# A change to a kernel

A Trainium2 kernel in raw Bass. Each change is traced through the code before it is run; then its result is given, and at the end why.

## The inputs

From the reference program:

~~~python
kernel_name = 'mk_perceiver_d1_seqx_r4_5b818a'
~~~

The reference program's inputs, by name, type and shape:

~~~text
x: float32 [2, 256, 256]
ctx_1024: float32 [2, 4096, 256]
L0_xattn_w_q: float32 [256, 1024]
L0_xattn_w_k: float32 [256, 1024]
L0_xattn_w_v: float32 [256, 1024]
L0_xattn_w_o: float32 [1024, 256]
L0_attn_wq: float32 [256, 256]
L0_attn_wk: float32 [256, 256]
L0_attn_wv: float32 [256, 256]
L0_attn_wo: float32 [256, 256]
L0_ffn_Wg: float32 [256, 8]
L0_ffn_bg: float32 [8]
L0_ffn_W1: float32 [8, 256, 256]
L0_ffn_b1: float32 [8, 256]
L0_ffn_W2: float32 [8, 256, 256]
L0_ffn_b2: float32 [8, 256]
~~~

## The kernel

This version passes the check below. Parts that the changes do not touch are left out, as marked.

~~~python
import math
from contextlib import ExitStack
import concourse.bass as bass
from concourse import mybir
FP32 = mybir.dt.float32
FP16 = mybir.dt.float16
BF16 = mybir.dt.bfloat16
ALU = mybir.AluOpType
ACT = mybir.ActivationFunctionType
AX = mybir.AxisListType
P = 128
B, TQ, TK, D = 2, 256, 4096, 256
T = B * TQ
NT = T // P
NC = D // P
# ... lines 16 to 18 left out
ORDER = tuple((hp, b) for b in range(B) for hp in range(3)) + tuple((i // 2, i % 2) for i in range(6, STEPS - 6)) + tuple(
    (hp, b) for b in range(B) for hp in range(HP - 3, HP))
DONE0 = STEPS - 3
FIRST1 = 3
SLOTS = TK // P
KCH = TK // 512
CS = 512 // P
# ... lines 26 to 31 stand in the diff
ES = 256.0
IQ = 11
DV = 7
# ... lines 35 to 37 left out
SCORE_BANKS = ((0, 1), (3, 4))
ACC = 2
FREE = 3
PK = 4
PV = 5
MX = 6
SIDE = 7
PERIODS = SLOTS // 4
PAIRS_A_STEP = SLOTS // 2
EARLY = 0
BY_PE = 4
TURNED = ((2, 3), (0, 1))
SECOND_Q, SECOND_K = 2, 3
LOWS = (4, 2, 3, 5, 6, 7)
BY_BANK = 2
SPLIT_AT = {g: (KCH + EARLY + g // 2, g % 2) for g in range(2 * (KCH - EARLY))}
NAT = 8
LEAD = 4
OT_IN, Y_IN, SPLIT_V_IN, SPLIT_K_IN, Q_IN = 1, 2, 3, 4, 6
TURN_IN = {3: 0, 4: 1, 5: 2, 6: 3}
VARIANCE_IN, ROOT_IN, NORMALISED_IN, XT_IN = 3, 4, 5, 7
# ... lines 59 to 71 left out
XN_BANKS, GATE_BANKS, BEST_BANKS, SUM_BANKS = (2, 4), (3, 5), (3, 7), (0, 6)
# ... lines 73 to 76 left out
AVERAGE_AFTER = {4: (0, None), 6: (1, 0), 8: (2, 1), 9: (3, 2), 11: (None, 3)}
# ... lines 78 to 82 left out
UNIT_BANKS = ((6, 3), (0, 2))
NU = 2 * KCH
NP = 8
NX = 4
# ... lines 87 to 90 left out
def perceiver(nc, x, ctx, wq, wk, wv, wo, aq, ak, av, ao, gw, gb, w1, b1, w2, b2, out):
# ... lines 92 to 94 left out
    def sem(name):
        return stack.enter_context(nc.semaphore(name))
    with stack:
        ps = stack.enter_context(nc.psum_tensor("ps", [P, 8, 512], FP32))
        ctx_hi = sb("ctx_hi", [P, B, KCH, NC, 512], FP16)
        ctx_lo = sb("ctx_lo", [P, B, KCH, NC, 512], FP16)
# ... lines 101 to 117 left out
        xnT = sb("xnT", [P, NC, T])
# ... lines 119 to 138 left out
        raw1 = [m[:, 1, :, :, :].rearrange("p u c k -> p (u c k)").bitcast(FP32)
                .rearrange("p (u t d) -> p u t d", u=KCH, d=D) for m in (ctx_hi, ctx_lo)]
        p_raw = probs[:, 0:NX, :, :]
        p_hi = probs[:, NX:NP, :, :].rearrange("p n h q -> p (n h q)").bitcast(FP16) \
            .rearrange("p (n h q) -> p n h q", n=NP, h=2)
        p_lo = psums[:, :, :, :, :].rearrange("p b k h q -> p (b k h q)").bitcast(FP16) \
            .rearrange("p (n h q) -> p n h q", n=NP, h=2)
        copies = psums[:, :, :, :, :].rearrange("p b k h q -> p b k (h q)")
        nat = spare[:, :].bitcast(FP16).rearrange("p (n i w) -> p n i w", n=NAT, i=2)
        hi32 = ctx_hi[:, :, :, :, :].rearrange("p b u c k -> p (b u c k)").bitcast(FP32)
        lo32 = ctx_lo[:, :, :, :, :].rearrange("p b u c k -> p (b u c k)").bitcast(FP32)
        w1_p, w2_p = (m.bitcast(FP16).rearrange("p (i e c n) -> p i e c n", i=2, e=E, c=NC)
# ... lines 151 to 157 stand in the diff
        v32 = v_sb[:, :, :, :, :].rearrange("p n s h d -> p (n s h d)").bitcast(FP32)
        rqk = wqk_raw[:, :, :, :, :].rearrange("p b i c n -> p (b i c n)").bitcast(BF16) \
            .rearrange("p (i g t) -> p i g t", i=2, g=4)
        rq, rk = rqk[:, 0, :, :], rqk[:, 1, :, :]
        square = lo32[:, 1024:2048].rearrange("p (n t) -> p n t", n=4)
# ... lines 163 to 167 left out
        ratio = [k32[:, 0:2048].rearrange("p (k w) -> p k w", k=2),
                 k32[:, 2048:4096].rearrange("p (k w) -> p k w", k=2),
                 halves[:, 0, :, :],
                 lo32[:, 4096:6144].rearrange("p (k w) -> p k w", k=2),
                 v32[:, 0:2048].rearrange("p (k w) -> p k w", k=2),
                 halves[:, 1, :, :],
                 lo32[:, 6144:8192].rearrange("p (k w) -> p k w", k=2),
# ... lines 175 to 177 left out
        o_T = lo32[:, 1536:2048].rearrange("p (n q) -> p n q", n=2)
# ... lines 179 to 215 left out
        s_xc = sem("s_xc")
        s_tn = sem("s_tn")
        s_hc = sem("s_hc")
        s_lc = sem("s_lc")
# ... lines 220 to 271 left out
        s_tc = sem("s_tc")
        s_vec = sem("s_vec")
# ... lines 274 to 279 stand in the diff
        s_sq = sem("s_sq")
        s_nm = sem("s_nm")
# ... lines 282 to 310 left out
        def at_least(eng, semaphore, count):
            if not (isinstance(count, int) and count <= 0):
                eng.wait_ge(semaphore, count)
# ... lines 314 to 331 left out
        def split_context_high(act, i, halves=(0, 1)):
            b, u = divmod(i, KCH)
            if b == 0:
                act.wait_ge(s_ctx[u], 16)
            else:
                act.wait_ge(s_raw[u], 32)
            if i >= NAT + BY_PE:
                act.wait_ge(s_dh[i % NAT], 16)
            parts = raw_parts(i)
            for raw, tiles in [parts[h] for h in halves if h < len(parts)]:
                last = nc.scalar.activation(nat_part(i, 0, tiles), raw, ACT.Copy)
            if 1 in halves:
                last.then_inc(s_th, 1)
            else:
                last.then_inc(s_t2, 1)
        def split_context_low(eng, ops, i, halves=(0, 1)):
            if 1 in halves:
                eng.wait_ge(s_th, i - BY_PE + 1)
# ... lines 350 to 368 left out
        def row_bank(i, b):
            return ROW_BANKS[i % len(ROW_BANKS)] if b else PV
# ... lines 371 to 392 left out
        def tail_constants(pool):
# ... lines 394 to 399 left out
            for base, step, mult in ((0, -32, 1), (15, 32, -1)):
                done += 1
                pool.wait_ge(s_tc, done)
                nc.gpsimd.affine_select(out=head_rows[:, :], in_=head_rows[:, :],
                                        compare_op=ALU.is_ge, fill=0.0, base=base,
                                        pattern=[[step, 4]], channel_multiplier=mult) \
                    .then_inc(s_tc, 1)
            pool.wait_ge(s_tc, done + 1)
            for i, r in enumerate((16, 17)):
# ... lines 409 to 415 left out
            for e in range(E):
                i = nc.gpsimd.memset(rank[:, :, e], float(E - e))
# ... lines 418 to 426 stand in the diff
            for w, part in enumerate(parts):
                rows = slice(64 * w, 64 * w + 64)
                pool.wait_ge(s_tc, TC + 1 + 2 * product + w)
                nc.gpsimd.tensor_copy(
                    place[rows, part, :, :].rearrange("p g (j n) -> p g j n", j=4)
# ... lines 432 to 434 left out
        def tail_pool(pool):
            pool.wait_ge(s_pv, STEPS * SLOTS)
            for t in range(NT):
                nc.gpsimd.memset(vx[:, t, :, SD:SD + 1], 1.0)
                i = nc.gpsimd.memset(vx[:, t, :, SD + 1:32], 0.0)
# ... lines 440 to 444 left out
            for i in range(B * LAST):
                pool.wait_ge(s_hh, i + 1)
                nc.gpsimd.tensor_tensor(hid_p[:, i % 4, 1, :], hid_m[:, i % 4, :],
                                        hid_p[:, i % 4, 0, :], ALU.subtract).then_inc(s_hl, 1)
        def turn_weights(pe, w):
            if w == 0:
                pe.wait_ge(s_aw, 4 * 16)
# ... lines 452 to 457 stand in the diff
                                      a_raw[:, w, t, c * P:(c + 1) * P], ident[:, :])
            mm.then_inc(s_at, 1)
        def take_turned(act, w):
            act.wait_ge(s_at, w + 1)
            if w < 2:
# ... lines 463 to 474 stand in the diff
            pe.wait_ge(s_ln, (2 + b) * LN)
            for c in range(NC):
                for t in range(2):
                    mm = pe.transpose(ps[:, PV, (2 * c + t) * P:(2 * c + t + 1) * P],
                                      xn[:, 2 * b + t, c * P:(c + 1) * P], ident[:, :])
# ... lines 480 to 485 stand in the diff
        def qk(pe, i, b):
            w, g = divmod(i, 4)
# ... lines 488 to 506 stand in the diff
            pe.wait_ge(s_sq, 8 * b + i + 1)
            pe.matmul(ps[:, row_bank(i, b), 0:TQ], sel[:, w, :], square_of(i, b),
# ... lines 509 to 544 left out
        def distances(pe, m, b, g, kt, jj):
# ... lines 546 to 557 left out
            for i, (k_part, q_part) in enumerate(((0, 0), (0, 1), (1, 0))):
                for j in (2 * jj, 2 * jj + 1):
                    rows, bank = slice(32 * j, 32 * j + 32), UNIT_BANKS[b][jj] + j % 2
                    pe.matmul(ps[:, bank, 0:TQ], qkx[rows, 1, k_part, g, keys],
                              qkx[rows, 0, q_part, g, queries], start=(i == 0), stop=(i == 2))
            for j in (2 * jj, 2 * jj + 1):
                rows, bank = slice(32 * j, 32 * j + 32), UNIT_BANKS[b][jj] + j % 2
# ... lines 565 to 567 left out
        def tail_pe(pe, turn_last, last_output):
# ... lines 569 to 577 left out
            def project_output(b):
                pe.wait_ge(s_xc, NC + B + 2 * b + 1)
# ... lines 580 to 588 left out
            def logits(b):
                pe.wait_ge(s_xc, NC + B + 2 * b + 2)
# ... lines 591 to 597 left out
            def values(b):
                pe.wait_ge(s_xc, NC + b + 1)
# ... lines 600 to 604 left out
            pe.wait_ge(s_ac, 4)
# ... lines 606 to 638 left out
            for u, (m, gg, b, g, kt, jj) in enumerate(attn_units()[16:]):
                distances(pe, m, b, g, kt, jj)
                summed, turned = AVERAGE_AFTER.get(u, (None, None))
# ... lines 642 to 745 left out
        def split_experts_high(act, k):
# ... lines 747 to 752 left out
            nc.scalar.activation(high, raw, ACT.Copy, scale=ES).then_inc(s_eh, 1)
# ... lines 754 to 758 left out
        def squares(act, i, b):
# ... lines 760 to 762 left out
            nc.scalar.activation(square_of(i, b), ps[:, row_bank(i, b), 0:TQ], ACT.Square,
                                 scale=(1.0, 0.5)[i // 4]) \
# ... lines 765 to 776 left out
        def take_placed(act, b, g):
# ... lines 778 to 780 left out
            nc.scalar.activation(rq[:, g, :], ps[:, PLACE_BANKS[b][g % 2][0], 0:TQ],
                                 ACT.Copy).then_inc(s_pq, 1)
        def tail_act(act, take_turned_output):
            def take_values(b):
                act.wait_ge(s_vp, 2 * b + 2)
                for t in (2 * b, 2 * b + 1):
                    nc.scalar.activation(vx[:, t, :, 0:SD],
                                         ps[:, t, 0:D].rearrange("p (h d) -> p h d", d=SD),
                                         ACT.Copy).then_inc(s_vx, 1)
# ... lines 790 to 810 left out
            def weights(gg):
                act.wait_ge(s_lg, gg + 1)
                nc.scalar.activation(ratio[gg], ratio[gg], ACT.Exp, scale=-2.0).then_inc(s_wt, 1)
# ... lines 814 to 827 left out
            def take_average(gg):
# ... lines 829 to 831 left out
                nc.scalar.activation(o_T[:, gg % 2, :], ps[:, 4 + gg % 2, 0:TQ], ACT.Copy).then_inc(s_oe, 1)
            def take_turned(n, b, bank):
                act.wait_ge(s_xt, NC + B + n)
                nc.scalar.activation(xnT[:, :, b * TQ:(b + 1) * TQ],
                                     ps[:, bank, :].rearrange("p (c t) -> p c t", c=NC), ACT.Copy) \
                    .then_inc(s_xc, 1)
# ... lines 838 to 878 left out
            for k in range(B * LAST + 1):
# ... lines 880 to 888 left out
                if k >= 1:
# ... lines 890 to 892 left out
                    nc.scalar.activation(hid_p[:, (k - 1) % 4, 0, :], hid_m[:, (k - 1) % 4, :],
                                         ACT.Copy).then_inc(s_hh, 1)
# ... lines 895 to 900 left out
        def row_vectors(dve):
# ... lines 902 to 917 left out
            sign, value, first, temp = (rvec[:, i:i + 1] for i in range(6, 10))
            nc.vector.tensor_tensor(first, r0, r1, ALU.add)
            link(nc.vector.tensor_tensor(temp, r2, r3, ALU.add))
            nc.vector.tensor_scalar(value, rk_, 1e6, rq_, ALU.mult, ALU.add).then_inc(s_vec, 1)
# ... lines 922 to 929 left out
        def low_rows(dve, i, b):
# ... lines 931 to 933 left out
            nc.vector.scalar_tensor_tensor(
                qkx[:, w, 1, g, tokens], ps[:, row_bank(i, b), 0:TQ], vecs[:, 1 - w:2 - w],
                qkx[:, w, 0, g, tokens], ALU.add, ALU.subtract).then_inc(s_lx, 1)
# ... lines 937 to 965 left out
        def ratios(dve, m, gg, b, kt, jj):
# ... lines 967 to 978 left out
            part = head_part(gg, kt, slice(2 * jj, 2 * jj + 2)).rearrange("p (h q) -> p h q", h=2)
            nc.vector.tensor_scalar(part, pair[:, :, 0:TQ], 0.0, None, ALU.max).then_inc(s_rt, 1)
            dve.wait_ge(s_rt, 2 * m + 1)
            nc.vector.scalar_tensor_tensor(part, pair[:, :, TQ:2 * TQ], 1e6, part,
                                           ALU.min, ALU.mult).then_inc(s_rt, 1)
        def tail_dve(dve, variance, normalised):
# ... lines 985 to 990 left out
            def take_turned(n, b, bank):
                dve.wait_ge(s_xt, NC + B + n)
                nc.vector.tensor_copy(xnT[:, :, b * TQ:(b + 1) * TQ],
                                      ps[:, bank, :].rearrange("p (c t) -> p c t", c=NC)).then_inc(s_xc, 1)
            def take_normalised(b):
                dve.wait_ge(s_xt, NC + B + 2 * b + 2)
                turned = ps[:, XN_BANKS[b], :].rearrange("p (c t) -> p c t", c=NC)
                cols = slice(b * TQ, (b + 1) * TQ)
                nc.vector.tensor_copy(xnT_p[:, 0, :, cols], turned).then_inc(s_xh, 1)
                take_turned(2 * b + 2, b, XN_BANKS[b])
                dve.wait_ge(s_xh, b + 1)
                nc.vector.tensor_tensor(xnT_p[:, 1, :, cols], turned, xnT_p[:, 0, :, cols],
# ... lines 1003 to 1008 stand in the diff
                inverses(dve, 1, k)
            for g in range(4):
# ... lines 1011 to 1016 left out
            def normalise(b):
                dve.wait_ge(s_ot, 4 * (b + 1))
                o = ps[:, 6:8, :].rearrange("p t (h d) -> p t h d", h=SH)
                for t in range(2):
                    i = nc.vector.reciprocal(orec[:, b, t, :], o[:, t, :, SD])
                i.then_inc(s_dv, 1)
                dve.wait_ge(s_dv, DV + b + 1)
                for t in range(2):
                    i = nc.vector.tensor_tensor(
                        xn[:, 2 * b + t, :].rearrange("p (h d) -> p h d", h=SH), o[:, t, :, 0:SD],
                        orec[:, b, t, :].unsqueeze(2).to_broadcast([P, SH, SD]), ALU.mult)
                i.then_inc(s_on2, 1)
            for u, (m, gg, b, g, kt, jj) in enumerate(attn_units()[16:]):
# ... lines 1030 to 1069 left out
            def masked(k):
# ... lines 1071 to 1075 left out
                nc.vector.tensor_tensor(hid_m[:, k % 4, :], hid[:, k % 4, :],
                                        ps[:, MASK_BANKS[k // NC % E], 0:TQ],
                                        ALU.mult).then_inc(s_hm, 1)
            def add_experts(b):
                dve.wait_ge(s_yo, LAST * (b + 1))
                nc.vector.scalar_tensor_tensor(
                    x_sb[:, 2 * b:2 * b + 2, :].rearrange("p t c -> p (t c)"), ps[:, SUM_BANKS[b], :],
                    1.0 / ES, x_sb[:, 2 * b:2 * b + 2, :].rearrange("p t c -> p (t c)"),
                    ALU.mult, ALU.add).then_inc(s_x1, 1)
# ... lines 1085 to 1107 left out
        def _(sp):
# ... lines 1109 to 1127 left out
            def load_context(u):
                for i in range(2):
                    to = last_raw[:, 2 * i:2 * i + 2, :] if u == KCH - 1 else raw1[i][:, u + 1, :, :]
                    first = 4 * (u % 2) + 2 * i
                    sp.dma_start(to, chunks[1, u // 2, :, first:first + 2, :]).then_inc(s_raw[u], 16)
            def turn_context(i, low):
                b, u = divmod(i, KCH)
                def low_done(i):
                    if i < KCH + EARLY:
                        sp.wait_ge(s_tl, i - BY_PE + 1)
# ... lines 1138 to 1141 left out
                else:
                    sp.wait_ge(s_th, i - BY_PE + 1)
# ... lines 1144 to 1157 left out
            def step(n):
# ... lines 1159 to 1168 left out
                if n == DONE0:
                    sp.wait_ge(s_v, DONE0 * KCH)
# ... lines 1171 to 1189 left out
        def _(pe):
# ... lines 1191 to 1197 left out
            def project_q(n, par, b):
                at_least(pe, s_vl, (n - 2) * KCH + Q_IN + 1)
                pe.wait_ge(s_wqk[par], load_count(n, par, 32))
                for c in range(NC):
                    mm = pe.matmul(ps[:, q_bank(n), 0:TQ], wqk_raw[:, par, 0, c, :],
                                   xnT[:, c, b * TQ:(b + 1) * TQ],
                                   start=(c == 0), stop=(c == NC - 1))
                mm.then_inc(s_q, 1)
            def project_k(j, n, par, b, bank):
                if j == 0:
                    pe.wait_ge(s_wkl, n + 1)
                if n == FIRST1:
                    pe.wait_ge(s_dh[j], 32 if j >= BY_PE else 16)
                    pe.wait_ge(s_dl[j], 32 if j >= BY_PE else 16)
                keys = slice(512 * j, 512 * (j + 1))
                for c in range(NC):
                    for i, (w, y) in enumerate(((wk_hi, ctx_hi), (wk_hi, ctx_lo), (wk_lo, ctx_hi))):
                        mm = pe.matmul(ps[:, bank, :], w[:, par, c, :], y[:, b, j, c, :],
                                       start=(c == 0 and i == 0), stop=(c == 1 and i == 2))
                mm.then_inc(s_k, 1)
            def turn_first(j):
                pe.wait_ge(s_ctx[j], 16)
                if j >= 2:
                    if j == 2:
                        pe.wait_ge(s_lc, 1)
                    else:
                        pe.wait_ge(s_hc, j)
                for c in range(NC):
                    for t in range(CS):
                        mm = pe.transpose(ps[:, TURNED[j == 1][c], t * P:(t + 1) * P],
                                          first_context(j)[0][:, t, c * P:(c + 1) * P], ident[:, :])
                mm.then_inc(s_tn, 1)
            def project_first_k(j, part):
                bank = (PV, PK)[j % 2]
                if part == 0:
                    at_least(pe, s_kl, j - 1)
                    if j == 0:
                        pe.wait_ge(s_wkl, 1)
                    if j < BY_PE:
                        pe.wait_ge(s_hc, j + 1)
                    else:
                        pe.wait_ge(s_dh[j], 16)
                    for w in (wk_hi, wk_lo):
                        for c in range(NC):
                            pe.matmul(ps[:, bank, :], w[:, 0, c, :], ctx_hi[:, 0, j, c, :],
                                      start=(w is wk_hi and c == 0), stop=False)
                    return
                if j < BY_PE:
                    pe.wait_ge(s_lc, j + 1)
                else:
                    pe.wait_ge(s_dl[j], 16)
                for c in range(NC):
                    mm = pe.matmul(ps[:, bank, :], wk_hi[:, 0, c, :], ctx_lo[:, 0, j, c, :],
# ... lines 1251 to 1256 left out
            def project_v(j, n, par, b, bank, halves=(0, 1)):
                if j == 0 and 0 in halves:
                    pe.wait_ge(s_wvl, n + 1)
                for t in [2 * half + i for half in halves for i in range(2)]:
                    toks = slice(t * P, (t + 1) * P)
                    k = 0
                    for c in range(NC):
                        for y, w in ((ctx_hi, wv_hi), (ctx_hi, wv_lo), (ctx_lo, wv_hi)):
                            mm = pe.matmul(ps[:, bank, t * P:(t + 1) * P], y[:, b, j, c, toks],
# ... lines 1266 to 1269 left out
            def maxima(u, n, par):
                j, t = divmod(u, 2)
                pe.wait_ge(s_kh, n * KCH + j + 1)
                if u == 0:
                    pe.wait_ge(s_qh, n + 1)
                if n:
                    pe.wait_ge(s_red, n * NU + u)
                else:
                    at_least(pe, s_red, u - 1)
                if (n, u) == (0, 0):
                    pe.wait_ge(s_ql, 1)
                if n and t == 0:
# ... lines 1282 to 1287 stand in the diff
                    pe.wait_ge(s_ya, STEPS - 2)
                bank = MX if n or t == 0 else SCORE_BANKS[0][0]
                for h in range(2):
                    rows = slice(64 * h, 64 * h + 64)
                    mm = pe.matmul(ps[:, bank + 1 - h, :], q_hi[rows, n % 3, t * P:(t + 1) * P],
                                   k_p[rows, par, 0, 512 * j:512 * (j + 1)], start=True, stop=True)
                mm.then_inc(s_mx, 1)
            def max_rows(n):
                pe.wait_ge(s_mn, n + 1)
                for t in range(2):
                    mm = pe.transpose(ps[:, SIDE, t * P:(t + 1) * P], m_neg[:, t, :], ident[:, :])
# ... lines 1299 to 1329 left out
            def scores(n, pair, par):
                for k in range(2):
                    s = 2 * pair + k
                    keys, cols = slice(s * P, (s + 1) * P), slice(k * TQ, (k + 1) * TQ)
                    for i, (k_part, q_part) in enumerate(((0, q_hi), (0, q_lo), (1, q_hi))):
# ... lines 1335 to 1346 left out
            def values_bank_free(n, q):
                at_least(pe, s_vl, n * KCH + q)
# ... lines 1349 to 1353 left out
                    pe.wait_ge(s_ya, n)
                if n + 2 < STEPS and q == Q_IN + 1:
# ... lines 1356 to 1361 stand in the diff
                    pe.wait_ge(s_lx, 8)
            def pv(g, s, n):
                pe.wait_ge(s_lo, g + 1)
                if s == 0:
                    at_least(pe, s_or, n)
# ... lines 1367 to 1386 left out
            def step(n):
                par, b, first = n % 2, ORDER[n][1], n == 0
                for q in range(PERIODS):
                    at_least(pe, s_exp, 4 * (n * PERIODS + q))
                    if q == 0:
                        scores_begin(n)
                    maxima(2 * q, n + 1, 1 - par)
                    shifts(n, (2 * q,))
                    scores(n, 2 * q, par)
                    shifts(n, (2 * q + 1,))
                    scores(n, 2 * q + 1, par)
                    maxima(2 * q + 1, n + 1, 1 - par)
                    values_bank_free(n, q)
                    project_v(q, n, par, b, PV)
                    m, j = divmod((n + 1) * KCH + q + 1, KCH)
                    if m < STEPS:
# ... lines 1403 to 1407 left out
                    if n == DONE0 and q in TURN_IN:
                        pe.wait_ge(s_red, (n + 1) * NU + 2 * q + 2)
                        turn_weights(pe, TURN_IN[q])
# ... lines 1411 to 1419 left out
                    if n == DONE0 + 1:
# ... lines 1421 to 1430 left out
            def last_step(n):
# ... lines 1432 to 1446 left out
                for pair in range(PAIRS_A_STEP):
# ... lines 1448 to 1454 left out
                    if pair in VALUES_AT:
                        j, parts = VALUES_AT[pair]
                        values_bank_free(n, j)
                        project_v(j, n, par, b, PV, parts)
# ... lines 1459 to 1465 left out
            pe.wait_ge(s_xc, NC)
            project_q(0, 0, 0)
            project_first_k(0, 1)
            turn_first(2)
            maxima(0, 0, 0)
            pe.wait_ge(s_lc, BY_BANK)
            maxima(1, 0, 0)
            pe.wait_ge(s_const, 5)
            for j in range(KCH):
                if j + 1 < KCH:
                    for part in range(2):
                        project_first_k(j + 1, part)
                if j + 3 < BY_PE:
                    turn_first(j + 3)
                if BY_PE <= j < KCH - 1:
# ... lines 1481 to 1483 left out
                maxima(2 * j, 0, 0)
# ... lines 1485 to 1487 left out
                maxima(2 * j + 1, 0, 0)
# ... lines 1489 to 1497 left out
        def _(act):
            def split_k(n, par):
                act.wait_ge(s_wqk[par], load_count(n, par, 32))
                at_least(act, s_k, (n - 1) * KCH)
                nc.scalar.activation(wk_hi[:, par, :, :], wqk_raw[:, par, 1, :, :], ACT.Copy,
                                     scale=WS).then_inc(s_wkh, 1)
            def split_v(n, par):
                act.wait_ge(s_wv[par], load_count(n, par, 16))
                at_least(act, s_v, (n - 1) * KCH)
                nc.scalar.activation(wv_hi[:, par, :, :], wv_raw[:, par, :, :], ACT.Copy,
                                     scale=WS).then_inc(s_wvh, 1)
            def take_q(n):
                act.wait_ge(s_q, n + 1)
                nc.scalar.activation(q_hi[:, n % 3, :], ps[:, q_bank(n), 0:TQ], ACT.Copy) \
                    .then_inc(s_qh, 1)
            def take_k(j, n, par, bank):
                act.wait_ge(s_k, n * KCH + j + 1)
                nc.scalar.activation(k_p[:, par, 0, 512 * j:512 * (j + 1)], ps[:, bank, :], ACT.Copy) \
                    .then_inc(s_kh, 1)
            def take_v(j, n, bank):
                act.wait_ge(s_v, n * KCH + j + 1)
                at_least(act, s_pv, n * SLOTS + CS * (j - NV + 1))
                nc.scalar.activation(v_sb[:, j % NV, :, :, XD:2 * XD],
                                     ps[:, bank, :].rearrange("p (t h d) -> p t h d", t=CS, h=2),
                                     ACT.Copy).then_inc(s_vc, 1)
            def take_turned_output(n):
                act.wait_ge(s_tt, n + 1)
                at_least(act, s_yx, n)
                nc.scalar.activation(o_turn[:, :], ps[:, out_bank(n), 0:TQ], ACT.Copy).then_inc(s_te, 1)
            def take_max(n):
                act.wait_ge(s_mt, n + 1)
                nc.scalar.activation(m_row[:, n % 2, :], ps[:, SIDE, 0:TQ], ACT.Copy, scale=1.0 / MS) \
                    .then_inc(s_mr, 1)
            def turned_first(j):
                act.wait_ge(s_tn, j + 1)
                turned = ps[:, TURNED[j == 1][0]:TURNED[j == 1][0] + 2, :]
                high_part = nc.scalar.activation(ctx_hi[:, 0, j, :, :], turned, ACT.Copy)
                if j < BY_BANK:
                    high_part.then_inc(s_hc, 1)
                    return
                nc.scalar.activation(copies[:, j % 2, :, :], turned, ACT.Copy).then_inc(s_hc, 1)
            def take_low_k(j):
                act.wait_ge(s_kn, j - BY_PE + 1)
                if j == BY_PE:
                    act.wait_ge(s_kl, BY_PE)
                nc.scalar.activation(k_p[:, 0, 1, 512 * j:512 * (j + 1)], ps[:, (PV, PK)[j % 2], :], ACT.Copy) \
                    .then_inc(s_kl, 1)
            def exponentials(n, pair):
                done = n * PAIRS_A_STEP + pair
                act.wait_ge(s_sc, done + 1)
                at_least(act, s_lo, 2 * done - NX + 2)
                s, first = 2 * pair % NX, score_bank(n, pair, 0)
                nc.scalar.activation(p_raw[:, s:s + 2, :, :].rearrange("p k h q -> p h k q"),
                                     ps[:, first:first + 2, :].rearrange("p h (k q) -> p h k q", k=2),
                                     ACT.Exp, scale=XSCALE).then_inc(s_exp, 2)
            def high(n, s):
                g = n * SLOTS + s
                act.wait_ge(s_exp, 2 * (g // 2) + 2)
                at_least(act, s_pv, g - NP + 1)
                nc.scalar.activation(p_hi[:, s % NP, :, :], p_raw[:, s % NX, :, :], ACT.Copy) \
                    .then_inc(s_ah, 1)
            def step(n):
                par, first = n % 2, n == 0
# ... lines 1561 to 1597 left out
            def last_step(n):
# ... lines 1599 to 1605 left out
                for pair in range(PAIRS_A_STEP):
# ... lines 1607 to 1610 left out
                    if pair in VALUES_AT and 1 in VALUES_AT[pair][1]:
                        take_v(VALUES_AT[pair][0], n, PV)
# ... lines 1613 to 1616 left out
            nc.scalar.activation(ge[:, 0, 0:1], var[:, 0:1], ACT.Exp, scale=0.0)
            split_k(0, 0)
            turned_first(0)
            act.wait_ge(s_xt, NC)
            for c in range(NC):
                nc.scalar.activation(xnT[:, c, :], ps[:, MX + c, :], ACT.Copy).then_inc(s_xc, 1)
            turned_first(1)
            split_context_high(act, BY_PE)
            take_q(0)
            for j in range(KCH):
                take_k(j, 0, 0, (PV, PK)[j % 2])
                if j + 2 < BY_PE:
                    turned_first(j + 2)
                if 1 <= j < BY_PE:
                    split_context_high(act, BY_PE + j)
                if j > BY_PE:
                    take_low_k(j - 1)
                if j == 3:
                    split_v(0, 0)
                if j == 4:
# ... lines 1637 to 1646 left out
        def _(dve):
# ... lines 1648 to 1659 left out
            def normalised(i, tiles):
# ... lines 1661 to 1664 left out
                ln_link(nc.vector.tensor_tensor(nw, r, r, ALU.mult), LN * i + 5)
                ln_link(nc.vector.tensor_tensor(nw, nw, v, ALU.mult), LN * i + 6)
                ln_link(nc.vector.tensor_scalar(nw, nw, -0.5, 1.5, ALU.mult, ALU.add), LN * i + 7)
                ln_link(nc.vector.tensor_tensor(r, r, nw, ALU.mult), LN * i + 8)
                for t in range(NT)[tiles]:
                    last = nc.vector.tensor_scalar(xn[:, t, :], x_sb[:, t, :], mv[:, t, 0:1],
                                                   rstd[:, t:t + 1], ALU.subtract, ALU.mult)
                last.then_inc(s_ln, 1)
            def layernorm(i, tiles):
                variance(i, tiles)
                normalised(i, tiles)
            def low_of_turned(j):
                dve.wait_ge(s_hc, j + 1)
                bank = TURNED[j == 1][0]
                nc.vector.tensor_tensor(ctx_lo[:, 0, j, :, :], ps[:, bank:bank + 2, :], ctx_hi[:, 0, j, :, :],
                                        ALU.subtract).then_inc(s_lc, 1)
            def low_part(lo, raw, hi):
                return nc.vector.scalar_tensor_tensor(
                    lo.rearrange("p c n -> p (c n)"), raw.rearrange("p c n -> p (c n)"), WS,
                    hi.rearrange("p c n -> p (c n)"), ALU.mult, ALU.subtract)
            def split_k(n, par):
                dve.wait_ge(s_wkh, n + 1)
                low_part(wk_lo[:, par, :, :], wqk_raw[:, par, 1, :, :], wk_hi[:, par, :, :]) \
                    .then_inc(s_wkl, 1)
            def split_v(n, par):
                dve.wait_ge(s_wvh, n + 1)
                low_part(wv_lo[:, par, :, :], wv_raw[:, par, :, :], wv_hi[:, par, :, :]) \
                    .then_inc(s_wvl, 1)
            def take_q(n):
                dve.wait_ge(s_qh, n + 1)
                nc.vector.tensor_tensor(q_lo[:, n % 3, :], ps[:, q_bank(n), 0:TQ], q_hi[:, n % 3, :],
                                        ALU.subtract).then_inc(s_ql, 1)
            def take_k(j, n, par, bank):
                keys = slice(512 * j, 512 * (j + 1))
                dve.wait_ge(s_kh, n * KCH + j + 1)
                nc.vector.tensor_tensor(k_p[:, par, 1, keys], ps[:, bank, :], k_p[:, par, 0, keys],
                                        ALU.subtract).then_inc(s_kl, 1)
            def maxima(u, n):
                j, t = divmod(u, 2)
                dve.wait_ge(s_mx, n * NU + u + 1)
                if u == 0:
                    at_least(dve, s_mn, n)
                bank = MX if n or t == 0 else SCORE_BANKS[0][0]
                nc.vector.tensor_reduce(m_part[:, j, t, :], ps[:, bank:bank + 2, :], AX.X, ALU.max) \
                    .then_inc(s_red, 1)
# ... lines 1710 to 1716 left out
            def take_v(j, n, bank):
                dve.wait_ge(s_vc, n * KCH + j + 1)
                chunk = v_sb[:, j % NV, :, :, :]
                nc.vector.tensor_tensor(chunk[:, :, :, 0:XD],
                                        ps[:, bank, :].rearrange("p (t h d) -> p t h d", t=CS, h=2),
                                        chunk[:, :, :, XD:2 * XD], ALU.subtract).then_inc(s_vl, 1)
# ... lines 1723 to 1749 left out
            def step(n):
                par, first = n % 2, n == 0
                for q in range(PERIODS):
# ... lines 1753 to 1758 left out
                    maxima(2 * q + 1, n + 1)
                    if q == PERIODS - 1:
                        take_max(n + 1)
                    if q == OT_IN and not first:
                        normalise(n - 1)
                    split_p(n * SLOTS + 4 * q + 1, 4 * q + 1)
                    if q == SPLIT_V_IN:
                        split_v(n + 1, 1 - par)
                    if q == SPLIT_K_IN and n + 2 < STEPS:
                        split_k(n + 2, par)
                    take_v(q, n, PV)
# ... lines 1770 to 1774 left out
                    if q == 0 and not first:
                        take_output(n - 1, n * SLOTS - 1)
                    if q == Y_IN and not first:
                        add_output(n - 1, ORDER[n - 1][1])
                    if q == Q_IN and n + 2 < STEPS:
                        take_q(n + 2)
# ... lines 1781 to 1786 stand in the diff
                    if n == DONE0 and q == NORMALISED_IN:
                        normalised(1, slice(0, 2))
                    if n == DONE0 + 1 and q in W1_IN:
                        split_experts_low(dve, W1_IN[q])
            def last_step(n):
# ... lines 1792 to 1810 left out
                for pair in range(PAIRS_A_STEP):
# ... lines 1812 to 1815 left out
                    if pair in VALUES_AT and 1 in VALUES_AT[pair][1]:
                        take_v(VALUES_AT[pair][0], n, PV)
# ... lines 1818 to 1821 left out
            dve.wait_ge(s_mz, 2)
            dve.wait_ge(s_x, 16)
            variance(0, slice(0, NT))
            normalised(0, slice(0, NT))
            split_k(0, 0)
            for j in range(BY_BANK):
                low_of_turned(j)
            take_q(0)
            take_k(0, 0, 0, PV)
            for j in range(KCH):
                maxima(2 * j, 0)
                if j == 4:
                    split_k(1, 1)
                if 1 <= j < BY_PE - 1:
                    take_k(j + 1, 0, 0, (PV, PK)[(j + 1) % 2])
                maxima(2 * j + 1, 0)
                if j == 0:
                    take_k(1, 0, 0, PK)
            take_max(0)
            split_v(0, 0)
            take_k(0, 1, 1, SECOND_K)
            take_q(1)
            for n in range(STEPS - 1):
                step(n)
            last_step(STEPS - 1)
# ... lines 1847 to 1852 left out
        def _(pool):
# ... lines 1854 to 1861 left out
            nc.gpsimd.tensor_scalar(minus[:, :], ident[:, :], -1.0, None, ALU.mult).then_inc(s_const, 1)
            tail_constants(pool)
            for i in LOWS:
                if i >= BY_PE:
                    split_context_low(pool, nc.gpsimd, i)
                else:
                    pool.wait_ge(s_hc, i + 1)
                    pool.wait_ge(s_lc, i)
                    nc.gpsimd.tensor_tensor(ctx_lo[:, 0, i, :, :], copies[:, i % 2, :, :], ctx_hi[:, 0, i, :, :],
                                            ALU.subtract).then_inc(s_lc, 1)
            def step(n):
                for s in range(SLOTS):
                    g = n * SLOTS + s
                    if n == DONE0 and s == ZERO_AT:
                        zero_rows(pool)
                    if n == DONE0 - 1 and s in PLACE_AT:
# ... lines 1878 to 1887 left out
                    at_least(pool, s_pv, g - NP + 1)
                    nc.gpsimd.tensor_tensor(p_lo[:, s % NP, :, :].rearrange("p h q -> p (h q)"),
                                            p_raw[:, s % NX, :, :].rearrange("p h q -> p (h q)"),
                                            p_hi[:, s % NP, :, :].rearrange("p h q -> p (h q)"),
                                            ALU.subtract).then_inc(s_lo, 1)
# ... lines 1893 to 1914 left out
~~~

## The check

Each version is built for the chip and then run in the instruction-level simulator with its race detector on. The run must end, and the outputs must be finite and agree with the reference within bounds. A version can fail by a data race, a semaphore race, a deadlock, NaN or inf, wrong values, a read of memory that it has not written, or a refusal by the build. The simulator fills memory that was never written with NaN and refuses most reads of bytes that still belong to an earlier tile.

## Change 1, to the kernel above

~~~diff
--- before.py
+++ after.py
@@ -26,6 +26,7 @@
 WS = 16.0
 XSCALE = XD ** -0.5 / WS
 MS = 256.0
+QS = 4.0
 SH, SD = 16, 16
 E, F = 8, 256
 EPS = 1e-5
@@ -151,7 +152,7 @@
                       for m in (spare[:, 0:4096], hi32[:, 4096:8192]))
         w_raw = hi32[:, 0:4096]
         a_raw = lo32[:, 0:2048].rearrange("p (w t n) -> p w t n", w=4, t=NC)
-        aqk_T = lo32[:, 2048:4096].rearrange("p (w c h d) -> p w c h d", w=2, c=NC, h=SH)
+        aqk_T = lo32[:, 2048:4096].bitcast(FP16).rearrange("p (i w c h d) -> p i w c h d", i=2, w=2, c=NC, h=SH)
         avo_T = lo32[:, 0:1024].rearrange("p (w c n) -> p w c n", w=2, c=NC)
         k32 = k_p[:, :, :, :].rearrange("p b i k -> p (b i k)").bitcast(FP32)
         qkx = spare[:, 4096:8192].bitcast(FP16).rearrange("p (w i g t) -> p w i g t", w=2, i=2, g=4)
@@ -274,6 +275,9 @@
         s_vone = sem("s_vone")
         s_at = sem("s_at")
         s_ac = sem("s_ac")
+        s_al = sem("s_al")
+        s_bh = sem("s_bh")
+        s_bl = sem("s_bl")
         s_y = sem("s_y")
         s_x1 = sem("s_x1")
         s_qk = sem("s_qk")
@@ -418,9 +422,10 @@
             i.then_inc(s_tc, 1)
         def zero_rows(pool):
             pool.wait_ge(s_v, DONE0 * KCH)
-            for w in range(2):
-                for c in range(NC):
-                    i = nc.gpsimd.memset(aqk_T[:, w, c, :, SD:32], 0.0)
+            for part in range(2):
+                for w in range(2):
+                    for c in range(NC):
+                        i = nc.gpsimd.memset(aqk_T[:, part, w, c, :, SD:32], 0.0)
             i.then_inc(s_vone, 1)
         def place_product(pool, product):
             parts = ((0, 0), (0, 1), (1, 0), (0, 2), (1, 1), (2, 0))[product]
@@ -452,6 +457,7 @@
                 pe.wait_ge(s_ya, DONE0)
             else:
                 pe.wait_ge(s_ac, w)
+                pe.wait_ge(s_al, min(w, 2))
             for c in range(NC):
                 for t in range(NC):
                     mm = pe.transpose(ps[:, SIDE, (NC * c + t) * P:(NC * c + t + 1) * P],
@@ -463,12 +469,26 @@
                 if w == 0:
                     act.wait_ge(s_vone, 1)
                 nc.scalar.activation(
-                    aqk_T[:, w, :, :, 0:SD].rearrange("p c h d -> p (c h) d"),
+                    aqk_T[:, 0, w, :, :, 0:SD].rearrange("p c h d -> p (c h) d"),
                     ps[:, SIDE, :].rearrange("p (h d) -> p h d", d=SD),
-                    ACT.Copy, scale=(1.0, -2.0)[w]).then_inc(s_ac, 1)
+                    ACT.Copy, scale=(QS, -2.0 * QS)[w]).then_inc(s_ac, 1)
             else:
                 nc.scalar.activation(avo_T[:, w - 2, :, :].rearrange("p c n -> p (c n)"),
                                      ps[:, SIDE, :], ACT.Copy).then_inc(s_ac, 1)
+        def take_turned_low(dve, w):
+            dve.wait_ge(s_ac, w + 1)
+            nc.vector.scalar_tensor_tensor(
+                aqk_T[:, 1, w, :, :, 0:SD].rearrange("p c h d -> p (c h) d"),
+                ps[:, SIDE, :].rearrange("p (h d) -> p h d", d=SD), (QS, -2.0 * QS)[w],
+                aqk_T[:, 0, w, :, :, 0:SD].rearrange("p c h d -> p (c h) d"),
+                ALU.mult, ALU.subtract).then_inc(s_al, 1)
+        def batch_parts(b):
+            return xnT[:, :, (1 - b) * TQ:(2 - b) * TQ].bitcast(FP16).rearrange("p c (i t) -> p c i t", i=2)
+        def take_batch_low(dve, b):
+            dve.wait_ge(s_bh, b + 1)
+            nc.vector.scalar_tensor_tensor(
+                batch_parts(b)[:, :, 1, :], ps[:, PV, :].rearrange("p (c t) -> p c t", c=NC), 1.0 / QS,
+                batch_parts(b)[:, :, 0, :], ALU.mult, ALU.subtract).then_inc(s_bl, 1)
         def transposes_batch(pe, b):
             if b == 0:
                 pe.wait_ge(s_vl, DONE0 * KCH + XT_IN + 1)
@@ -480,6 +500,8 @@
             mm.then_inc(s_xt, 1)
         def take_batch(act, b):
             act.wait_ge(s_xt, NC + b + 1)
+            nc.scalar.activation(batch_parts(b)[:, :, 0, :], ps[:, PV, :].rearrange("p (c t) -> p c t", c=NC),
+                                 ACT.Copy, scale=1.0 / QS).then_inc(s_bh, 1)
             nc.scalar.activation(xnT[:, :, b * TQ:(b + 1) * TQ],
                                  ps[:, PV, :].rearrange("p (c t) -> p c t", c=NC), ACT.Copy) \
                 .then_inc(s_xc, 1)
@@ -488,19 +510,21 @@
             if b == 0:
                 pe.wait_ge(s_vl, (DONE0 + 1) * KCH + i + 1)
             if (b, i) == (0, 0):
-                pe.wait_ge(s_ac, 2)
-                pe.wait_ge(s_xc, NC + 1)
+                pe.wait_ge(s_al, 2)
+                pe.wait_ge(s_bl, 1)
             if (b, i) == (1, 0):
+                pe.wait_ge(s_bl, 2)
                 pe.wait_ge(s_xc, NC + 2)
                 pe.wait_ge(s_rt, 2 * 16)
                 pe.wait_ge(s_vl, STEPS * KCH)
             if b == 1 and i >= len(ROW_BANKS):
                 pe.wait_ge(s_lx, 8 * b + i - len(ROW_BANKS) + 1)
             for c in range(NC):
-                mm = pe.matmul(ps[:, row_bank(i, b), 0:TQ],
-                               aqk_T[:, w, c, 4 * g:4 * g + 4, :].rearrange("p h d -> p (h d)"),
-                               xnT[:, c, b * TQ:(b + 1) * TQ],
-                               start=(c == 0), stop=(c == NC - 1))
+                for k, (w_part, x_part) in enumerate(((0, 0), (0, 1), (1, 0))):
+                    mm = pe.matmul(ps[:, row_bank(i, b), 0:TQ],
+                                   aqk_T[:, w_part, w, c, 4 * g:4 * g + 4, :].rearrange("p h d -> p (h d)"),
+                                   batch_parts(b)[:, c, x_part, :],
+                                   start=(c == 0 and k == 0), stop=(c == NC - 1 and k == 2))
             mm.then_inc(s_qk, 1)
         def lengths(pe, i, b):
             w = i // 4
@@ -1003,6 +1027,7 @@
                                         ALU.subtract).then_inc(s_xl, 1)
             variance(2, slice(2, NT))
             normalised(2, slice(2, NT))
+            take_batch_low(dve, 1)
             for i in range(8):
                 low_rows(dve, i, 1)
             for k in range(IQ):
@@ -1282,6 +1307,7 @@
                     pe.wait_ge(s_kl, n * KCH + j + 1)
                 if n == DONE0 + 1 and t == 0 and j - 1 in TURN_IN:
                     pe.wait_ge(s_ac, TURN_IN[j - 1] + 1)
+                    pe.wait_ge(s_al, min(TURN_IN[j - 1] + 1, 2))
                 if n == STEPS - 1 and t == 0 and j == OT_IN + 1:
                     pe.wait_ge(s_te, STEPS - 2)
                 if n == STEPS - 1 and t == 0 and j == Y_IN + 1:
@@ -1356,6 +1382,7 @@
                     pe.wait_ge(s_ql, n + 3)
                 if (n, q) == (DONE0 + 1, 0):
                     pe.wait_ge(s_xc, NC + 1)
+                    pe.wait_ge(s_bl, 1)
                 if n == DONE0 + 1:
                     at_least(pe, s_lx, q)
                 if n == DONE0 + 2:
@@ -1781,6 +1808,10 @@
                     if first and q == Q_IN:
                         dve.wait_ge(s_const, 4)
                         row_vectors(dve)
+                    if n == DONE0 and q in TURN_IN and TURN_IN[q] < 2:
+                        take_turned_low(dve, TURN_IN[q])
+                    if n == DONE0 and q == XT_IN:
+                        take_batch_low(dve, 0)
                     if n == DONE0 and q == VARIANCE_IN:
                         dve.wait_ge(s_ya, DONE0)
                         variance(1, slice(0, 2))
~~~

### Trace

1. The diff, hunk by hunk.
 - `QS = 4.0` is added.
 - `aqk_T` becomes an FP16 view of `lo32[:, 2048:4096]`, with a new part axis i=2.
 - Semaphores `s_al`, `s_bh` and `s_bl` are added.
 - `zero_rows` clears the pad columns of both parts on Pool.
 - `turn_weights` gains a wait on `s_al` before it rewrites bank SIDE.
 - `take_turned` writes the high part at scale QS. New `take_turned_low` (DVE) reads SIDE and writes part 1. New `batch_parts` is an FP16 view of the other batch's columns of `xnT`. New `take_batch_low` (DVE) reads bank PV.
 - `take_batch` (ACT) gains a first activation that writes part 0 and increments `s_bh`.
 - `qk` runs three FP16 products per c and waits on `s_al` and `s_bl`.
 - The tail, `maxima`, `values_bank_free` and the DVE `step` gain the matching calls and waits.

2. Sizes. `lo32[:, 2048:4096]` is 2048 words, or 4096 halves. The axes i·w·c·h give 2·2·2·16 = 128, so d = 32, as before (2·2·16·32 = 2048). The slice `4*g:4*g+4` with d=32 gives 128 stationary columns. `batch_parts` takes 256 fp32 per c, or 512 halves, so i=2 and t=256. The moving operand `[:, c, x_part, :]` is 256 contiguous halves, the output is 256 fp32 in one bank, and both operands are FP16. The slice starts at word 0 or 256, so it is aligned. The bitcast is on a three-dimensional slice whose last dimension is contiguous, while the printed bitcasts of other views are mostly flat. That leaves a small doubt about the builder and no printed reason for refusal.

3. Are the pads written for both parts? Pool loops part, w, c: eight memsets on `SD:32`, the last incrementing `s_vone`. ACT waits `s_vone` 1 for w=0. DVE writes only `0:SD` of part 1. Each Pool core works its own partitions in order, and the last memset completes only when all eight cores have signalled. PE reaches part 1 after `s_al` 2, which follows `s_ac`, which follows `s_vone`. Closed. Pool waits `s_v` at DONE0*KCH before touching these bytes, and the byte range is unchanged.

4. Scales. Weights carry 4 and -8, and `batch_parts` carries 1/4 in both parts. `take_turned_low` computes 4·ps minus high, and `take_batch_low` computes ps/4 minus high. The products hh, hl and lh therefore give the old values, with low·low, about 2^-22 relative, dropped. Normalised inputs over 4 stay far below the FP16 maximum. Flags: start on (c=0,k=0), stop on (c=1,k=2), six matmuls in one group. `lengths` follows on PE as before. No value fault is seen.

5. SIDE bank at n = DONE0. q=3: PE turns w=0, ACT takes it (`s_ac` 1), DVE waits `s_ac >= 1`, reads SIDE and raises `s_al` to 1. q=4: `maxima(8, n+1)` has j=4, j-1=3, and waits `s_ac` 1 and `s_al` 1 before it writes bank 7. `turn_weights(1)` waits `s_al` 1. w=2 waits 2. w=3 waits min(3,2)=2, a count that is reached. After w=1, j=5 waits `s_al` 2. After w=3, j=7 waits `s_ac` 4 and `s_al` 2. Every DVE read precedes the next PE write.

6. Does the DVE wait close a cycle? At q=3 DVE stands at the end of its period, after `maxima(7)`, `split_p` and `take_v(3)`. PE's `turn_weights(0)` needs `s_red` through unit 7, which DVE has done. ACT's take of w=0 is in left-out lines, but PE already waited on `s_ac` 1 before the q=4 scores, so ACT cannot have placed it behind those scores. The score exponentials of q=3 need `s_lo` only for earlier slots. No cycle is seen.

7. `xnT` for b=0. `batch_parts(0)` is columns 256:512, batch 1's input for `project_q`. The last steps of ORDER are b=1, so step STEPS-1 needs them. `take_q(n + 2)` runs at q=6 with n+2 < STEPS, so the last projection is at n = DONE0, q=6. `transposes_batch(0)` waits `s_vl` DONE0*KCH+8, which is q=7, later on the same PE. ACT waits `s_xt` NC+1, and matmuls complete in order, so the old read is finished. DVE's low write follows `s_bh` 1. Closed.

8. Readers for b=0. `qk(0,0)` waits `s_bl` 1, which covers the ACT high write through `s_bh`. The removed `s_xc` wait guarded the fp32 columns, which `qk` no longer reads; `values(0)` still waits `s_xc` NC+1. PV: `values_bank_free` at (DONE0+1, 0) waits `s_xc` NC+1 and `s_bl` 1, so both readers of PV are done before `project_v` rewrites it.

9. DVE `take_batch_low(0)` at q=7 comes after `take_v(7)`, which PE's transpose needs. ACT's call site is left out. The natural place is q=7, and no printed line puts it behind a later DVE result.

10. b=1. ACT's first activation writes `batch_parts(1)`, columns 0:256, which hold batch 0's fp32 rows. Does anyone still read those? `values(0)` on PE waits only `s_xc` NC+1 and by its name and wait reads them. If it is issued before `transposes_batch(1)`, the wait on `s_xt` NC+2 covers it. The calls lie in left-out lines 606 to 638. `transposes_batch(1)` needs `s_ln` 3*LN from the tail's `normalised(2)`. The call sites are not settled by print.

11. The second activation writes columns 256:512, where `batch_parts(0)` lay. All eight `qk(i,0)` are on PE before the batch 1 transpose, so that is ordered. `take_turned(…, 0, …)` later overwrites columns 0:256. It depends on `normalise(0)`, whose definition on DVE comes after `low_rows(7, 1)`, which needs the last `qk(7,1)`. Closed by DVE order and `s_on2`.

12. Tail progress. DVE runs `normalised(2)`, then waits `s_bh` 2. PE transposes after `s_ln`, ACT takes, DVE raises `s_bl` 2, and PE's `qk(0,1)` goes on. No cycle is printed.

13. Two readers of PV. ACT raises `s_bh` on its first activation and at once reads PV again, while DVE starts reading PV on that count. The Trainium skill (PSUM page) says ScalarE-read with VectorE-read on one bank and quadrant raises a collision on the chip. Nothing orders these two reads, so on hardware this is a real hazard. No memory is changed by either, so an access-based race detector sees no read/write pair. Whether the simulator counts read against read is not shown. This is the strongest suspicion and stays partly open.

14. Weighing. Counts, shapes, scales and rewrites of SIDE and PV close. Two items remain: the concurrent reads of PV, and the hidden order of `values(0)` against the batch 1 transpose, both of which would be B. The riskiest new access is the FP16 write over the other batch's `xnT` columns, closed for b=0 by `act.wait_ge(s_xt, NC + b + 1)` behind the last `project_q`. The forecast is a pass, with B as the main alternative.

Verdict before the run: it passes the check (chance of passing: 66 in 100).

### Result

The version failed with a data race.

~~~text
PsumBankConflict: PSUM bank conflict (core 0): DVE READ(ps) and the earlier Activation READ(ps) both use PSUM bank 5, partitions 0-31, and nothing orders them: the earlier instruction is Activation instruction #909 and engine DVE is only synchronized with Activation instructions through #908.
Prior Instruction I-20277 : ACT Activation out=[dt.float32@xnT_set:[[1024, 128], [512, 2], [1, 256]]] in=[dt.float32@ps_set+2560:[[4096, 128], [1, 512]], 0, 1, 0] func=ActivationFunctionType.Copy  update:S[s_xc]++1
Current Instruction I-22677 : DVE TensorScalarPtr wait:S[s_bh]>=1 out=[dt.float16@xnT_set+768:[[2048, 128], [1024, 2], [1, 256]]] in=[dt.float32@ps_set+2560:[[4096, 128], [1, 512]], 0.25, dt.float16@xnT_set+512:[[2048, 128], [1024, 2], [1, 256]]] op0=AluOpType.mult reverse0=False op1=AluOpType.subtract reverse1=False apply_transpose=False is_tensor_scalar_addr=False is_scalar_tensor_tensor=True is_tensor_tensor_scan=False negate_second_output=False  update:S[s_bl]++1
~~~

## Trying a fix

Step 13 found this fault. The message's bank 5 is PV: Activation #909 is the `s_xc` activation of `take_batch`, and the `s_bh` wait covers only #908. `take_batch_low` must wait for both; one wait there serves both batches. SIDE has a single ACT reader.

~~~diff
--- before.py
+++ after.py
@@ -487,4 +487,5 @@
         def take_batch_low(dve, b):
             dve.wait_ge(s_bh, b + 1)
+            dve.wait_ge(s_xc, NC + b + 1)
             nc.vector.scalar_tensor_tensor(
                 batch_parts(b)[:, :, 1, :], ps[:, PV, :].rearrange("p (c t) -> p c t", c=NC), 1.0 / QS,
~~~

ACT raises `s_xc` to `NC + b + 1` on its second read of PV, so DVE's read comes after both. That activation waits for nothing from DVE, so no cycle is added, and PE's `s_bl` waits now cover all three readers. The main remaining risk is the order of `values(0)` against the batch 1 write over columns 0:256, which likely rests on left-out tail lines and could show as a hidden race. Chance of passing: 75 in 100.

The patched version passed the check.

The run confirms that the added wait cures the fault; the version was not run on a chip. It gives up only the overlap of the two reads that had to be ordered. The kept `s_bh` wait is redundant beside it. "SIDE has a single ACT reader" is false: `take_max` reads `ps[:, SIDE, 0:TQ]` too; what holds is that `take_turned` reads it once for each `s_ac` count. The doubt about `values(0)` rested on left-out lines, and no race showed.

## Why change 1 failed

The rule comes from the failing run's message and the Trainium skill's PSUM page: two engines on one bank and quadrant conflict even when both only read. Before the change ScalarE alone read these transposes, once per batch, and PE waited on `s_xc` before reusing the bank. On a chip the page reports `PSUM_COLLISION` and mostly wrong data for such reads; whether these two overlap in time there was not run.

The trace in hindsight. Step 13 found the exact pair, then discounted it: "an access-based race detector sees no read/write pair". It leaned without support on the check ignoring two reads, while granting that this was not shown. The PSUM page that it cites counts reads against reads.

Step 13 also said "No memory is changed by either". That holds for bank PV, but it does not make the pair harmless: colliding reads mostly return wrong data, which both instructions would then write into `xnT`. Step 14 repeated the error by ranking a pass above a pair already known to be unordered. The printed wait `dve.wait_ge(s_bh, b + 1)`, beside the second activation of `take_batch` that reads PV after the `s_bh` count, was enough to decide.

Step 8 is right that both engines finish with PV before `project_v`, but that orders them against PE, not against each other. Step 9 looked at `take_batch_low(0)` only for progress.

Step 10 left the order of `values(0)` against the second batch's transpose open. The patched version touches neither and passed, so the left-out lines gave no fault there in the check.

To carry over. When a change adds a second engine's read of a PSUM bank, check that it is ordered, before or after, against each access of every other engine to the same bank and quadrant, not merely after the instruction that produced the data. Two unordered reads by different engines count as a conflict.
